# Per-batch weight projection with top-8 softmax router mixing and residual

A Trainium2 kernel in raw Bass, and a series of changes to it. Each change is traced through the code, then its result is given.

The kernel takes the 64 batches as 32 pairs through a software pipeline: each step transposes and routes a new pair, scores and normalises the pair before it, and projects and finishes the pair before that. Every step has eight slots, and four prologue steps, a loop of seven trips with four steps each, and two closing steps cover all pairs. The tensor engine transposes and scores with float32 operands and routes and projects with float32r operands; operands of the routing and projection matmuls are split into high and low parts, which the scalar, vector and gpsimd engines write. `scores_ps` holds `z_ps`, `logits_ps` and `kept_t_ps` in one PSUM bank, and `out_sb` first holds the raw weights and expert biases before it holds output. All order between engines and DMAs comes from hand-written semaphore waits, most of which count finished pieces, slots, pairs or batches.

## The reference

~~~python
import numpy as np
import jax
import jax.numpy as jnp
def _softmax(x, axis=-1):
    return jax.nn.softmax(x, axis=axis)
def _gelu(x):
    return jax.nn.gelu(x, approximate=True)
def _silu(x):
    return jax.nn.silu(x)
def _sigmoid(x):
    return jax.nn.sigmoid(x)
def _layernorm(x, axis=-1, eps=1e-05):
    m = jnp.mean(x, axis=axis, keepdims=True)
    v = jnp.var(x, axis=axis, keepdims=True)
    return (x - m) / jnp.sqrt(v + eps)
def _scatter_add(tgt, idx, src, axis=0):
    return tgt.at[idx].add(src)
def _segment_sum(src, seg, n):
    return jax.ops.segment_sum(src, seg, n)
kernel_name = 'mk_adaln_ffn_d1_seqx_r2_8be9c0'
def setup_inputs(seed: int=0):
    np.random.seed(seed)
    _w = jnp.asarray
    def _rec_inputs():
        import jax
        import jax.numpy as jnp
        _rk = jax.random.key(seed)
        x = -7.109e-05 + 0.9999 * jax.random.normal(jax.random.fold_in(_rk, 1), (64, 128, 2048), jnp.float32)
        _lenS = 128 - jax.random.randint(jax.random.fold_in(_rk, 7), (64,), 0, max(1, 128 // 4) + 1, jnp.int32)
        _lenS2 = 128 - jax.random.randint(jax.random.fold_in(_rk, 8), (64,), 0, max(1, 128 // 4) + 1, jnp.int32)
        itok_B_0_15 = jax.random.randint(jax.random.fold_in(_rk, 11), (64,), 0, 16, jnp.int32)
        return (x, itok_B_0_15)
    x, itok_B_0_15 = _rec_inputs()
    def _L0_cond_setup():
        import jax, jax.numpy as jnp
        import numpy as np
        B, C, T = (64, 128, 2048)
        S, D = (16, 128)
        key = jax.random.key(seed)
        k1, k2, k3 = jax.random.split(key, 3)
        x = jax.random.normal(k1, (B, C, T), dtype=jnp.float32)
        condition = jax.random.randint(k2, (B,), 0, S, dtype=jnp.int64)
        bound = float(np.sqrt(6.0 / C))
        weights = jax.random.uniform(k3, (S, C, D), dtype=jnp.float32, minval=-bound, maxval=bound)
        return {'x': x, 'condition': condition, 'weights': weights}
    _L0_cond_all = _L0_cond_setup()
    _L0_cond_in = {k: v for k, v in _L0_cond_all.items() if k in ('weights',)}
    del _L0_cond_all
    def _L0_ffn_setup():
        import jax, jax.numpy as jnp
        import numpy as np
        K_TOP = 8
        key = jax.random.key(seed)
        k1, k2, k3 = jax.random.split(key, 3)
        B, S, H, E = (4, 2048, 2048, 64)
        hidden_states = jax.random.normal(k1, (B, S, H), dtype=jnp.float32)
        router_weight = jax.random.normal(k2, (E, H), dtype=jnp.float32)
        router_bias = jnp.zeros((E,), dtype=jnp.float32)
        expert_bias = jax.random.normal(k3, (E, H), dtype=jnp.float32) * 0.1
        return {'hidden_states': hidden_states, 'router_weight': router_weight, 'router_bias': router_bias, 'expert_bias': expert_bias}
    _L0_ffn_all = _L0_ffn_setup()
    _L0_ffn_in = {k: v for k, v in _L0_ffn_all.items() if k in ('router_weight', 'router_bias', 'expert_bias')}
    del _L0_ffn_all
    return {'x': x, 'itok_B_0_15': itok_B_0_15, 'L0_cond_weights': _L0_cond_in['weights'], 'L0_ffn_router_weight': _L0_ffn_in['router_weight'], 'L0_ffn_router_bias': _L0_ffn_in['router_bias'], 'L0_ffn_expert_bias': _L0_ffn_in['expert_bias']}
def reference(x, itok_B_0_15, L0_cond_weights, L0_ffn_router_weight, L0_ffn_router_bias, L0_ffn_expert_bias):
    import jax
    import jax.numpy as jnp
    def _L0_cond_ref(x, condition, weights):
        import jax, jax.numpy as jnp
        import numpy as np
        B, C, T = (64, 128, 2048)
        S, D = (16, 128)
        W = weights[condition]
        return jnp.einsum('bct,bcd->bdt', x, W)
    def _L0_ffn_ref(hidden_states, router_weight, router_bias, expert_bias):
        import jax, jax.numpy as jnp
        import numpy as np
        K_TOP = 8
        B, S, H = hidden_states.shape
        E = router_weight.shape[0]
        T = B * S
        flat = hidden_states.reshape(T, H)
        logits = jnp.einsum('th,eh->te', flat, router_weight) + router_bias
        scores = jax.nn.softmax(logits, axis=-1)
        topk_w, topk_idx = jax.lax.top_k(scores, K_TOP)
        w_sum = topk_w.sum(axis=-1, keepdims=True)
        w_dense = jnp.zeros((T, E), dtype=scores.dtype).at[jnp.arange(T)[:, None], topk_idx].add(topk_w)
        bias_mix = jnp.einsum('te,eh->th', w_dense, expert_bias)
        out = flat * w_sum + bias_mix
        return out.reshape(B, S, H)
    x = x + _L0_ffn_ref(_L0_cond_ref(x, itok_B_0_15, L0_cond_weights), L0_ffn_router_weight, L0_ffn_router_bias, L0_ffn_expert_bias)
    return x
_drawn_inputs = setup_inputs
def setup_inputs(seed=0):
    import zlib
    import numpy as np
    out = dict(_drawn_inputs(seed))
    spreads = {'L0_ffn_router_bias': (0.0, 0.1)}
    factors = {}
    for name, (base, spread) in spreads.items():
        noise = np.random.default_rng([zlib.crc32(name.encode()), seed]).standard_normal(out[name].shape)
        drawn = base * np.exp(spread * noise) if base else spread * noise
        out[name] = jnp.asarray(drawn.astype(out[name].dtype))
    for name, factor in factors.items():
        out[name] = (out[name] * factor).astype(out[name].dtype)
    return out
~~~

## The kernel

This version passes the check below.

~~~python
from contextlib import ExitStack
import concourse.bass as bass
from concourse import mybir
F32 = mybir.dt.float32
F32R = mybir.dt.float32r
I32 = mybir.dt.int32
ALU = mybir.AluOpType
ACT = mybir.ActivationFunctionType
AX = mybir.AxisListType
P = 128
PIECE = 512
LOWEST = -3.0e38
XRING = 8
UNROLL = 4
def adaln_router(nc, x, condition, weights, router_weight, router_bias, expert_bias, out):
    B, C, T = x.shape
    S, _, D = weights.shape
    E = router_weight.shape[0]
    PIECES = T // PIECE
    SLOTS = 2 * PIECES
    BLOCKS = PIECE // P
    TB = T // P
    HALF = T // 2
    PH = PIECES // 2
    LOOPS = B // 2 // UNROLL - 1
    assert C == P and D == P and E == 64 and B % (2 * UNROLL) == 0 and PIECES == 4
    with ExitStack() as ctx:
        def sb(name, shape, dt=F32):
            return ctx.enter_context(nc.sbuf_tensor(name, shape, dt))
        def bank(name):
            return ctx.enter_context(nc.psum_tensor(name, [P, PIECE], F32))
        def sem(name):
            return ctx.enter_context(nc.semaphore(name))
        ident = sb("ident", [P, P])
        cond_sb = sb("cond_sb", [1, B], I32)
        bias_sb = sb("bias_sb", [P, E])
        router_hl = sb("router_hl", [P, TB, 2, E], F32R)
        expert_hl = sb("expert_hl", [P, T], F32R)
        w_all_hl = sb("w_all_hl", [P, 2, S, D], F32R)
        x_sb = sb("x_sb", [P, XRING, T])
        x_hi = sb("x_hi", [P, 2, T], F32R)
        x_lo = sb("x_lo", [P, 2, T], F32R)
        out_sb = sb("out_sb", [P, 2, T])
        w_sb = sb("w_sb", [P, 4, D])
        w_hl = sb("w_hl", [P, 8, 2, D], F32R)
        xt_hi = sb("xt_hi", [P, 2, BLOCKS, 2, P], F32R)
        xt_lo = sb("xt_lo", [P, 2, BLOCKS, 2, P], F32R)
        kept_t_hi = sb("kept_t_hi", [P, 2, 2, P], F32R)
        kept_t_lo = sb("kept_t_lo", [P, 2, 2, P], F32R)
        w_sum = sb("w_sum", [P, 2, 2])
        zt_sb = sb("zt_sb", [P, 2, P])
        z_sb = sb("z_sb", [P, 2, E])
        logits = sb("logits", [P, 2, E])
        rest = sb("rest", [P, 2, E])
        top8 = sb("top8", [P, 2, 8])
        neg_max = sb("neg_max", [P, 2])
        e_all = sb("e_all", [P, 2, E])
        e_rest = sb("e_rest", [P, 2, E])
        e_kept = sb("e_kept", [P, 2, E])
        sums = sb("sums", [P, 2, 2])
        inv_sums = sb("inv_sums", [P, 2, 2])
        kept_twice = sb("kept_twice", [P, 2, 2, E])
        w_all = out_sb[:, 0, :].rearrange("p (s d) -> p s d", s=S)
        expert_sb = out_sb[:, 1, :]
        router_sb = x_sb[0:E, XRING - 1, :]
        xt_ps = [bank(f"xt_ps{i}") for i in range(4)]
        p_ps = [bank(f"p_ps{i}") for i in range(2)]
        zt_ps = bank("zt_ps")
        scores_ps = bank("scores_ps")
        z_ps = scores_ps[:, 0:4 * E]
        logits_ps = scores_ps[:, 4 * E:6 * E]
        kept_t_ps = scores_ps[:, 0:2 * P]
        x_loaded = [sem(f"x_loaded{i}") for i in range(XRING)]
        out_stored = [sem(f"out_stored{i}") for i in range(2)]
        router_loaded = sem("router_loaded")
        w_loaded = sem("w_loaded")
        expert_loaded = sem("expert_loaded")
        bias_loaded = sem("bias_loaded")
        cond_loaded = sem("cond_loaded")
        ident_zero = sem("ident_zero")
        ident_ready = sem("ident_ready")
        router_in_ps = sem("router_in_ps")
        router_hi_ready = sem("router_hi_ready")
        router_ready = sem("router_ready")
        expert_hi_ready = sem("expert_hi_ready")
        expert_ready = sem("expert_ready")
        w_all_hi_ready = sem("w_all_hi_ready")
        w_all_ready = sem("w_all_ready")
        xt_in_ps = sem("xt_in_ps")
        xt_hi_ready = sem("xt_hi_ready")
        xt_lo_ready = sem("xt_lo_ready")
        p_ready = sem("p_ready")
        finished = sem("finished")
        routed = sem("routed")
        x_hi_ready = sem("x_hi_ready")
        x_lo_ready = sem("x_lo_ready")
        w_hl_ready = sem("w_hl_ready")
        w_ready = sem("w_ready")
        zt_ready = sem("zt_ready")
        z_in_ps = sem("z_in_ps")
        z_ready = sem("z_ready")
        logits_in_ps = sem("logits_in_ps")
        logits_ready = sem("logits_ready")
        top8_ready = sem("top8_ready")
        rest_ready = sem("rest_ready")
        neg_max_ready = sem("neg_max_ready")
        exp_ready = sem("exp_ready")
        e_kept_ready = sem("e_kept_ready")
        inv_ready = sem("inv_ready")
        kept_ready = sem("kept_ready")
        w_sum_ready = sem("w_sum_ready")
        kept_t_in_ps = sem("kept_t_in_ps")
        kept_t_hi_ready = sem("kept_t_hi_ready")
        kept_t_ready = sem("kept_t_ready")
        def is_loop(m):
            return not isinstance(m, int)
        def wait(eng, s, value):
            if is_loop(value) or value > 0:
                eng.wait_ge(s, value)
        def steps(eng, step):
            for j in range(-UNROLL, 0):
                i = UNROLL + j
                step(0, j, True, i >= 1, i >= 2)
            with eng.Fori(0, LOOPS) as m:
                for j in range(UNROLL):
                    step(m, j, True, True, True)
            step(LOOPS, 0, False, True, True)
            step(LOOPS, 1, False, False, True)
        def loads(m, o, r):
            return 16 * (m + (2 * o + r) // XRING + 1)
        block = ctx.enter_context(nc.Block())
        @block.sync
        def _(sp):
            def load(m, o, r):
                b = 8 * m + 2 * o + r
                wait(sp, finished, PIECES * (b - XRING + 1))
                place = (2 * o + r) % XRING
                sp.dma_start(x_sb[:, place, :], x[b, :, :]).then_inc(x_loaded[place], 16)
            def store(m, o, r):
                b = 8 * m + 2 * o + r
                for h in range(2):
                    sp.wait_ge(finished, PIECES * b + PH * (h + 1))
                    sp.dma_start(out[b, :, h * HALF:(h + 1) * HALF],
                                 out_sb[:, r, h * HALF:(h + 1) * HALF]).then_inc(out_stored[r], 16)
            sp.dma_start(router_sb, router_weight).then_inc(router_loaded, 16)
            load(0, 0, 0)
            load(0, 0, 1)
            sp.dma_start(cond_sb[:, :], condition).then_inc(cond_loaded, 16)
            sp.dma_start(w_all, weights.rearrange("s c d -> c s d")).then_inc(w_loaded, 16)
            load(0, 1, 0)
            load(0, 1, 1)
            sp.dma_start(bias_sb[:, :], router_bias.to_broadcast([P, E])).then_inc(bias_loaded, 16)
            for r in range(2):
                sp.dma_start(expert_sb[r * E:(r + 1) * E, :], expert_bias).then_inc(expert_loaded, 16)
            load(0, 2, 0)
            load(0, 2, 1)
            sp.wait_ge(router_in_ps, 1)
            for r in range(2):
                load(0, 3, r)
                store(0, 0, r)
            with sp.Fori(0, LOOPS) as m:
                for i in range(UNROLL, 2 * UNROLL):
                    for r in range(2):
                        load(m, i, r)
                        store(m, i - 3, r)
            for o in range(1, UNROLL):
                for r in range(2):
                    store(LOOPS, o, r)
            for s in out_stored:
                sp.wait_ge(s, 16 * B)
        @block.tensor
        def _(pe):
            def transposes(m, o, v):
                r, n = v % 2, v // 2
                if n == 0:
                    pe.wait_ge(x_loaded[(2 * o + r) % XRING], loads(m, o, r))
                wait(pe, xt_lo_ready, SLOTS * (4 * m + o) + v - 3)
                for q in range(BLOCKS):
                    c0 = n * PIECE + q * P
                    last = pe.transpose(xt_ps[v % 4][:, q * P:(q + 1) * P],
                                        x_sb[:, (2 * o + r) % XRING, c0:c0 + P], ident[:, :])
                last.then_inc(xt_in_ps, 1)
            def route(m, o, n):
                i = 4 * m + o
                if n == 0:
                    wait(pe, zt_ready, i)
                pe.wait_ge(xt_lo_ready, SLOTS * i + 2 * n + 2)
                for q in range(BLOCKS):
                    t = n * BLOCKS + q
                    for xt in (xt_hi, xt_lo):
                        last = pe.matmul(zt_ps[:, 0:2 * P],
                                         router_hl[:, t, :, :].rearrange("p a e -> p (a e)"),
                                         xt[:, n % 2, q, :, :].rearrange("p r c -> p (r c)"),
                                         start=(t == 0 and xt is xt_hi),
                                         stop=(t == TB - 1 and xt is xt_lo))
                last.then_inc(routed, 1)
            def turn_z(m, o):
                i = 4 * m + o
                wait(pe, kept_t_ready, i)
                wait(pe, logits_ready, i)
                pe.wait_ge(zt_ready, i + 1)
                for r in range(2):
                    last = pe.transpose(z_ps[:, r * 2 * E:(r + 1) * 2 * E], zt_sb[:, r, :], ident[:, :])
                last.then_inc(z_in_ps, 1)
            def score(m, o):
                i = 4 * m + o
                pe.wait_ge(w_ready, 2 * i + 2)
                pe.wait_ge(z_ready, i + 1)
                for r in range(2):
                    last = pe.matmul(logits_ps[:, r * E:(r + 1) * E], w_sb[:, (2 * o + r) % 4, :],
                                     z_sb[:, r, :], start=True, stop=True)
                last.then_inc(logits_in_ps, 1)
            def turn_kept(m, o):
                i = 4 * m + o
                pe.wait_ge(kept_ready, 2 * i + 2)
                for r in range(2):
                    last = pe.transpose(kept_t_ps[:, r * P:(r + 1) * P],
                                        kept_twice[:, r, :, :].rearrange("p a e -> p (a e)"), ident[:, :])
                last.then_inc(kept_t_in_ps, 1)
            def project(m, o, v):
                r, n = v // PIECES, v % PIECES
                b = 8 * m + 2 * o + r
                if n % PH == 0:
                    pe.wait_ge(x_lo_ready, 2 * b + n // PH + 1)
                wait(pe, finished, PIECES * b + n - 1)
                acc = p_ps[n % 2][:, :]
                cols = slice(n * PIECE, (n + 1) * PIECE)
                w = w_hl[:, (2 * o + r) % 8, :, :]
                if n == 0:
                    pe.wait_ge(w_hl_ready, b + 1)
                pe.matmul(acc, w[:, 0, :], x_hi[:, r, cols], start=True, stop=False)
                pe.matmul(acc, w[:, 0, :], x_lo[:, r, cols], start=False, stop=False)
                pe.matmul(acc, w[:, 1, :], x_hi[:, r, cols], start=False, stop=False)
                if v == 0:
                    pe.wait_ge(kept_t_ready, 4 * m + o + 1)
                pe.matmul(acc, kept_t_hi[:, o % 2, r, :], expert_hl[:, cols], start=False, stop=False)
                pe.matmul(acc, kept_t_lo[:, o % 2, r, :], expert_hl[:, cols],
                          start=False, stop=True).then_inc(p_ready, 1)
            pe.wait_ge(ident_ready, 1)
            pe.wait_ge(router_loaded, 16)
            for t in range(TB):
                q = t % (TB // 2)
                last = pe.transpose(p_ps[t // (TB // 2)][:, q * E:(q + 1) * E],
                                    router_sb[:, t * P:(t + 1) * P], ident[0:E, 0:E])
            last.then_inc(router_in_ps, 1)
            def step(m, j, new, mid, old):
                i = UNROLL + j
                for v in range(SLOTS):
                    if new:
                        transposes(m, i, v)
                    if mid and v == 3:
                        score(m, i - 1)
                    if mid and v == 7:
                        turn_kept(m, i - 1)
                    if old:
                        if i == 2 and v == 0:
                            pe.wait_ge(expert_ready, 1)
                        project(m, i - 2, v)
                    if mid and v == 1:
                        turn_z(m, i - 1)
                    if mid and v == 0:
                        route(m, i - 1, PIECES - 1)
                    if new and v in (2, 4, 6):
                        if i == 0 and v == 2:
                            pe.wait_ge(router_ready, 2)
                        route(m, i, v // 2 - 1)
            steps(pe, step)
        @block.scalar
        def _(act):
            def xt_high(m, o, v):
                r, n = v % 2, v // 2
                i = 4 * m + o
                act.wait_ge(xt_in_ps, SLOTS * i + v + 1)
                wait(act, routed, PIECES * i + n - 1)
                act.copy(xt_hi[:, n % 2, :, r, :],
                         xt_ps[v % 4][:, :].rearrange("p (q c) -> p q c", c=P)).then_inc(xt_hi_ready, 1)
            def x_high(m, o, r, h):
                b = 8 * m + 2 * o + r
                act.wait_ge(x_loaded[(2 * o + r) % XRING], loads(m, o, r))
                wait(act, p_ready, PIECES * (b - 1))
                cols = slice(h * HALF, (h + 1) * HALF)
                act.copy(x_hi[:, r, cols], x_sb[:, (2 * o + r) % XRING, cols]).then_inc(x_hi_ready, 1)
            def zt_copy(m, o):
                i = 4 * m + o
                act.wait_ge(routed, PIECES * (i + 1))
                act.copy(zt_sb[:, :, :], zt_ps[:, 0:2 * P].rearrange("p (r c) -> p r c", r=2)).then_inc(zt_ready, 1)
            def exponentials(m, o):
                i = 4 * m + o
                wait(act, inv_ready, i)
                act.wait_ge(neg_max_ready, i + 1)
                for r in range(2):
                    act.activation(e_all[:, r, :], logits[:, r, :], ACT.Exp, bias=neg_max[:, r:r + 1],
                                   accum_out=sums[:, 1, r:r + 1]).then_inc(exp_ready, 1)
                act.wait_ge(rest_ready, 2 * i + 2)
                for r in range(2):
                    act.activation(e_rest[:, r, :], rest[:, r, :], ACT.Exp,
                                   bias=neg_max[:, r:r + 1]).then_inc(exp_ready, 1)
            def kept_high(m, o):
                i = 4 * m + o
                wait(act, p_ready, SLOTS * (i - 1))
                act.wait_ge(kept_t_in_ps, i + 1)
                act.copy(kept_t_hi[:, o % 2, :, :],
                         kept_t_ps.rearrange("p (r c) -> p r c", r=2)).then_inc(kept_t_hi_ready, 1)
            act.wait_ge(router_in_ps, 1)
            for g in range(2):
                act.copy(router_hl[:, g * TB // 2:(g + 1) * TB // 2, 0, :],
                         p_ps[g][:, :].rearrange("p (t e) -> p t e", e=E)).then_inc(router_hi_ready, 1)
            def step(m, j, new, mid, old):
                i = UNROLL + j
                for v in range(SLOTS):
                    if mid and v == 1:
                        zt_copy(m, i - 1)
                    if new:
                        xt_high(m, i, v)
                    if mid and v == 7:
                        kept_high(m, i - 1)
                    if old and v in (0, 2):
                        x_high(m, i - 2, 1, v // 2)
                    if mid and v in (5, 6):
                        x_high(m, i - 1, 0, v - 5)
                    if mid and v == 4:
                        exponentials(m, i - 1)
            steps(act, step)
        @block.vector
        def _(dve):
            def xt_low(m, o, v):
                r, n = v % 2, v // 2
                dve.wait_ge(xt_hi_ready, SLOTS * (4 * m + o) + v + 1)
                dve.tensor_tensor(xt_lo[:, n % 2, :, r, :], xt_ps[v % 4][:, :].rearrange("p (q c) -> p q c", c=P),
                                  xt_hi[:, n % 2, :, r, :].bitcast(F32), ALU.subtract).then_inc(xt_lo_ready, 1)
            def z_sum(m, o):
                dve.wait_ge(z_in_ps, 4 * m + o + 1)
                dve.tensor_reduce(z_sb[:, :, :], z_ps.rearrange("p (r a e) -> p r e a", r=2, a=2),
                                  AX.X, ALU.add).then_inc(z_ready, 1)
            def add_bias(m, o):
                i = 4 * m + o
                dve.wait_ge(logits_in_ps, i + 1)
                wait(dve, exp_ready, 4 * i)
                dve.tensor_tensor(logits[:, :, :], logits_ps.rearrange("p (r e) -> p r e", r=2),
                                  bias_sb[:, :].unsqueeze(1).to_broadcast([P, 2, E]),
                                  ALU.add).then_inc(logits_ready, 1)
            def top(m, o):
                for r in range(2):
                    dve.max(top8[:, r, :], logits[:, r, :]).then_inc(top8_ready, 1)
                dve.wait_ge(top8_ready, 2 * (4 * m + o) + 2)
                dve.tensor_scalar(neg_max[:, :], top8[:, :, 0], -1.0, None,
                                  ALU.mult).then_inc(neg_max_ready, 1)
                for r in range(2):
                    dve.match_replace(rest[:, r, :], top8[:, r, :], logits[:, r, :],
                                      LOWEST).then_inc(rest_ready, 1)
            def keep(m, o):
                i = 4 * m + o
                dve.wait_ge(exp_ready, 4 * i + 4)
                for r in range(2):
                    dve.scalar_tensor_tensor(e_kept[:, r, :], e_all[:, r, :], 1.0, e_rest[:, r, :],
                                             ALU.mult, ALU.subtract,
                                             accum_out=sums[:, 0, r:r + 1]).then_inc(e_kept_ready, 1)
                dve.wait_ge(e_kept_ready, 2 * i + 2)
                dve.reciprocal(inv_sums[:, :, :], sums[:, :, :]).then_inc(inv_ready, 1)
            def norm(m, o):
                i = 4 * m + o
                wait(dve, kept_t_in_ps, i)
                dve.wait_ge(inv_ready, i + 1)
                for r in range(2):
                    dve.tensor_scalar(kept_twice[:, r, :, :],
                                      e_kept[:, r, :].unsqueeze(1).to_broadcast([P, 2, E]),
                                      inv_sums[:, 0, r:r + 1], None, ALU.mult).then_inc(kept_ready, 1)
                wait(dve, finished, SLOTS * (i - 1))
                dve.tensor_tensor(w_sum[:, o % 2, :], sums[:, 0, :], inv_sums[:, 1, :],
                                  ALU.mult).then_inc(w_sum_ready, 1)
            def kept_low(m, o):
                dve.wait_ge(kept_t_hi_ready, 4 * m + o + 1)
                dve.tensor_tensor(kept_t_lo[:, o % 2, :, :],
                                  kept_t_ps.rearrange("p (r c) -> p r c", r=2),
                                  kept_t_hi[:, o % 2, :, :].bitcast(F32), ALU.subtract).then_inc(kept_t_ready, 1)
            def finish(m, o, v):
                r, n = v // PIECES, v % PIECES
                cols = slice(n * PIECE, (n + 1) * PIECE)
                if v == 0:
                    dve.wait_ge(w_sum_ready, 4 * m + o + 1)
                if n == 0:
                    wait(dve, out_stored[r], 32 * (4 * m + o))
                dve.wait_ge(p_ready, SLOTS * (4 * m + o) + v + 1)
                dve.scalar_tensor_tensor(out_sb[:, r, cols], p_ps[n % 2][:, :], w_sum[:, o % 2, r:r + 1],
                                         x_sb[:, (2 * o + r) % XRING, cols],
                                         ALU.mult, ALU.add).then_inc(finished, 1)
            for g in range(2):
                dve.wait_ge(router_hi_ready, g + 1)
                dve.tensor_tensor(router_hl[:, g * TB // 2:(g + 1) * TB // 2, 1, :],
                                  p_ps[g][:, :].rearrange("p (t e) -> p t e", e=E),
                                  router_hl[:, g * TB // 2:(g + 1) * TB // 2, 0, :].bitcast(F32),
                                  ALU.subtract).then_inc(router_ready, 1)
            def step(m, j, new, mid, old):
                i = UNROLL + j
                for v in range(SLOTS):
                    if new:
                        xt_low(m, i, v)
                    if mid and v == 7:
                        kept_low(m, i - 1)
                    if mid and v == 2:
                        z_sum(m, i - 1)
                    if mid and v == 3:
                        if i == 1:
                            dve.wait_ge(bias_loaded, 16)
                        add_bias(m, i - 1)
                        dve.wait_ge(logits_ready, 4 * m + i)
                    if mid and v == 5:
                        keep(m, i - 1)
                    if old:
                        if i == 2 and v == 0:
                            dve.wait_ge(w_all_ready, 1)
                            dve.wait_ge(expert_ready, 1)
                        finish(m, i - 2, v)
                    if mid and v == 3:
                        top(m, i - 1)
                    if mid and v == 5:
                        norm(m, i - 1)
            steps(dve, step)
        @block.gpsimd
        def _(pool):
            pool.memset(ident[:, :], 0.0).then_inc(ident_zero, 1)
            pool.wait_ge(ident_zero, 1)
            pool.affine_select(out=ident[:, :], in_=ident[:, :], compare_op=ALU.not_equal, fill=1.0, base=0,
                               pattern=[[-1, P]], channel_multiplier=1).then_inc(ident_ready, 1)
            pool.wait_ge(w_loaded, 16)
            pool.tensor_copy(w_all_hl[:, 0, :, :], w_all).then_inc(w_all_hi_ready, 1)
            pool.wait_ge(w_all_hi_ready, 1)
            pool.tensor_tensor(w_all_hl[:, 1, :, :], w_all, w_all_hl[:, 0, :, :].bitcast(F32),
                               ALU.subtract).then_inc(w_all_ready, 1)
            pool.wait_ge(cond_loaded, 16)
            pool.wait_ge(w_all_ready, 1)
            def split_expert_bias():
                pool.wait_ge(expert_loaded, 32)
                pool.tensor_copy(expert_hl[:, :], expert_sb).then_inc(expert_hi_ready, 1)
                pool.wait_ge(expert_hi_ready, 1)
                pool.tensor_tensor(expert_hl[E:2 * E, :], expert_sb[E:2 * E, :],
                                   expert_hl[E:2 * E, :].bitcast(F32), ALU.subtract).then_inc(expert_ready, 1)
                pool.wait_ge(expert_ready, 1)
            def pick_weights(m, o, r):
                b = 8 * m + 2 * o + r
                w = w_hl[:, (2 * o + r) % 8, :, :]
                wait(pool, p_ready, PIECES * (b - 7))
                s = pool.value_load(cond_sb[0:1, bass.ds(b, 1)], min_val=0, max_val=S - 1)
                pool.tensor_copy(w, w_all_hl[:, :, bass.ds(s, 1), :].rearrange("p h a d -> p h (a d)")
                                 .bitcast(F32)).then_inc(w_hl_ready, 1)
                pool.wait_ge(w_hl_ready, b + 1)
                wait(pool, logits_in_ps, 4 * m + o - 1)
                pool.tensor_tensor(w_sb[:, (2 * o + r) % 4, :], w[:, 0, :].bitcast(F32),
                                   w[:, 1, :].bitcast(F32), ALU.add).then_inc(w_ready, 1)
            def x_low(m, o, r, h):
                b = 8 * m + 2 * o + r
                cols = slice(h * HALF, (h + 1) * HALF)
                pool.wait_ge(x_hi_ready, 2 * b + h + 1)
                pool.tensor_tensor(x_lo[:, r, cols], x_sb[:, (2 * o + r) % XRING, cols],
                                   x_hi[:, r, cols].bitcast(F32), ALU.subtract).then_inc(x_lo_ready, 1)
            def step(m, j, new, mid, old):
                i = UNROLL + j
                if old:
                    for h in range(2):
                        x_low(m, i - 2, 1, h)
                if new:
                    for r in range(2):
                        pick_weights(m, i, r)
                if i == 0:
                    split_expert_bias()
                if mid:
                    for h in range(2):
                        x_low(m, i - 1, 0, h)
            steps(pool, step)
_INS = ["x", "itok_B_0_15", "L0_cond_weights", "L0_ffn_router_weight", "L0_ffn_router_bias", "L0_ffn_expert_bias"]
def kernel(**inputs):
    import numpy as np
    import concourse.bacc as bacc
    from concourse.bass_utils import run_bass_kernel_spmd
    nc = bacc.Bacc("TRN2", target_bir_lowering=False, num_devices=1)
    arrays, aps = {}, []
    for name in _INS:
        a = np.ascontiguousarray(inputs[name])
        if a.ndim == 1:
            a = a.reshape(1, -1)
        arrays[name] = a
        aps.append(nc.dram_tensor(name, a.shape, mybir.dt.from_np(a.dtype), kind="ExternalInput").ap())
    shape = inputs["x"].shape
    aps.append(nc.dram_tensor("out", shape, F32, kind="ExternalOutput").ap())
    adaln_router(nc, *aps)
    r = run_bass_kernel_spmd(nc, [arrays], core_ids=[0])
    return r.results[0]["out"]
~~~

## The check

Each version is built for the chip and then run in the instruction-level simulator with its race detector on. The run must end, and the outputs must be finite and agree with the reference within bounds. A version can fail by a data race (a PSUM bank conflict among them), a semaphore race, a deadlock, NaN or inf, wrong values, a read of memory that it has not written, or a refusal by the build. The simulator fills memory that was never written with NaN and refuses most reads of bytes that still belong to an earlier tile.

## Change 1, to the kernel above

~~~diff
--- before.py
+++ after.py
@@ -248,10 +248,6 @@
                 for v in range(SLOTS):
                     if new:
                         transposes(m, i, v)
-                    if mid and v == 3:
-                        score(m, i - 1)
-                    if mid and v == 7:
-                        turn_kept(m, i - 1)
                     if old:
                         if i == 2 and v == 0:
                             pe.wait_ge(expert_ready, 1)
@@ -310,10 +306,10 @@
                 for v in range(SLOTS):
                     if mid and v == 1:
                         zt_copy(m, i - 1)
+                    if mid and v == 7:
+                        kept_high(m, i - 1)
                     if new:
                         xt_high(m, i, v)
-                    if mid and v == 7:
-                        kept_high(m, i - 1)
                     if old and v in (0, 2):
                         x_high(m, i - 2, 1, v // 2)
                     if mid and v in (5, 6):
~~~

The change removes the calls of `score` and `turn_kept` from the tensor engine's step and puts `kept_high` ahead of `xt_high` in the scalar engine's. Two things are to be checked: whether `logits_in_ps` and `kept_t_in_ps` reach the values that `add_bias` and `kept_high` wait for, and whether `xt_high` at `v == 7` can always be reached behind `kept_high`.

Only `score` raises `logits_in_ps` and only `turn_kept` raises `kept_t_in_ps`. The tensor engine's `step` held their only calls, so both semaphores stay at 0.

In the step with `i == 1` the vector engine finishes `xt_low` at slot 3, which brings `xt_lo_ready` to 12, and enters `add_bias` for pair 0, which waits for `logits_in_ps` 1. It stops there. `top` stands behind it, so `neg_max_ready` stays 0, and the scalar engine, past `xt_high` at slot 4, stops in `exponentials` at its wait for 1. The tensor engine reaches slot 6, where `route` of piece 2 waits for `xt_lo_ready` 14 against 12. The gpsimd engine waits in `x_low` for `x_hi_ready` 1, whose `x_high` stands at slot 5, and sync waits in `store` for `finished` 2. No engine is left to move.

`kept_high` at slot 7 would wait for `kept_t_in_ps` 1 against 0, so `xt_high` behind it cannot be reached either. The scalar engine has already stopped at slot 4.

Verdict: it deadlocks.

Result: the version deadlocked.

~~~text
DeadlockException: Deadlock detected!
simulate(): machine quiescent with 51 timeline(s) still parked — deadlock:
  core 0 I-1731: parked on DeviceAcquire { device: Engine { engine: Activation, component: WAIT_STAGE }, role: OTHER, parts: DeviceParts { mask: 65535, mode: 0 } }
  core 0 I-1731: parked on SemWait { wait: SyncWait { sync_type: semaphore, id: 141, ant_name: Some("neg_max_ready"), wait_mode: sem_ge_imm, wait_value: Some(1), wait_reg: None }, receive_overhead_ns: 8 }
  core 0 I-1732: parked on DeviceAcquire { device: Engine { engine: Activation, component: WAIT_STAGE }, role: OTHER, parts: DeviceParts { mask: 65535, mode: 0 } }
  core 0 I-1734: parked on DeviceAcquire { device: Engine { engine: Activation, component: WAIT_STAGE }, role: OTHER, parts: DeviceParts { mask: 65535, mode: 0 } }
[cut]
~~~

## Change 2, to the kernel above

~~~diff
--- before.py
+++ after.py
@@ -71,6 +71,7 @@
         logits_ps = scores_ps[:, 4 * E:6 * E]
         kept_t_ps = scores_ps[:, 0:2 * P]
         x_loaded = [sem(f"x_loaded{i}") for i in range(XRING)]
+        first_half_loaded = [sem(f"first_half_loaded{i}") for i in range(2)]
         out_stored = [sem(f"out_stored{i}") for i in range(2)]
         router_loaded = sem("router_loaded")
         w_loaded = sem("w_loaded")
@@ -126,6 +127,8 @@
                     step(m, j, True, True, True)
             step(LOOPS, 0, False, True, True)
             step(LOOPS, 1, False, False, True)
+        def first(m, o):
+            return not is_loop(m) and 4 * m + o == 0
         def loads(m, o, r):
             return 16 * (m + (2 * o + r) // XRING + 1)
         block = ctx.enter_context(nc.Block())
@@ -143,11 +146,13 @@
                     sp.dma_start(out[b, :, h * HALF:(h + 1) * HALF],
                                  out_sb[:, r, h * HALF:(h + 1) * HALF]).then_inc(out_stored[r], 16)
             sp.dma_start(router_sb, router_weight).then_inc(router_loaded, 16)
-            load(0, 0, 0)
-            load(0, 0, 1)
+            for h, landed in ((0, first_half_loaded), (1, x_loaded)):
+                for r in range(2):
+                    cols = slice(h * HALF, (h + 1) * HALF)
+                    sp.dma_start(x_sb[:, r, cols], x[r, :, cols]).then_inc(landed[r], 16)
+            load(0, 1, 0)
             sp.dma_start(cond_sb[:, :], condition).then_inc(cond_loaded, 16)
             sp.dma_start(w_all, weights.rearrange("s c d -> c s d")).then_inc(w_loaded, 16)
-            load(0, 1, 0)
             load(0, 1, 1)
             sp.dma_start(bias_sb[:, :], router_bias.to_broadcast([P, E])).then_inc(bias_loaded, 16)
             for r in range(2):
@@ -172,7 +177,9 @@
         def _(pe):
             def transposes(m, o, v):
                 r, n = v % 2, v // 2
-                if n == 0:
+                if first(m, o) and n == 0:
+                    pe.wait_ge(first_half_loaded[r], 16)
+                if n == (PH if first(m, o) else 0):
                     pe.wait_ge(x_loaded[(2 * o + r) % XRING], loads(m, o, r))
                 wait(pe, xt_lo_ready, SLOTS * (4 * m + o) + v - 3)
                 for q in range(BLOCKS):
@@ -308,6 +315,12 @@
             def step(m, j, new, mid, old):
                 i = UNROLL + j
                 for v in range(SLOTS):
+                    if i == 0 and v == 4:
+                        act.wait_ge(w_loaded, 16)
+                        act.copy(w_all_hl[:, 0, :, :], w_all).then_inc(w_all_hi_ready, 1)
+                    if i == 1 and v == 3:
+                        act.wait_ge(expert_loaded, 32)
+                        act.copy(expert_hl[:, :], expert_sb).then_inc(expert_hi_ready, 1)
                     if mid and v == 1:
                         zt_copy(m, i - 1)
                     if new:
@@ -393,6 +406,11 @@
             def step(m, j, new, mid, old):
                 i = UNROLL + j
                 for v in range(SLOTS):
+                    if i == 1 and v == 4:
+                        dve.wait_ge(expert_hi_ready, 1)
+                        dve.tensor_tensor(expert_hl[E:2 * E, :], expert_sb[E:2 * E, :],
+                                          expert_hl[E:2 * E, :].bitcast(F32),
+                                          ALU.subtract).then_inc(expert_ready, 1)
                     if new:
                         xt_low(m, i, v)
                     if mid and v == 7:
@@ -422,20 +440,11 @@
             pool.wait_ge(ident_zero, 1)
             pool.affine_select(out=ident[:, :], in_=ident[:, :], compare_op=ALU.not_equal, fill=1.0, base=0,
                                pattern=[[-1, P]], channel_multiplier=1).then_inc(ident_ready, 1)
-            pool.wait_ge(w_loaded, 16)
-            pool.tensor_copy(w_all_hl[:, 0, :, :], w_all).then_inc(w_all_hi_ready, 1)
             pool.wait_ge(w_all_hi_ready, 1)
             pool.tensor_tensor(w_all_hl[:, 1, :, :], w_all, w_all_hl[:, 0, :, :].bitcast(F32),
                                ALU.subtract).then_inc(w_all_ready, 1)
             pool.wait_ge(cond_loaded, 16)
             pool.wait_ge(w_all_ready, 1)
-            def split_expert_bias():
-                pool.wait_ge(expert_loaded, 32)
-                pool.tensor_copy(expert_hl[:, :], expert_sb).then_inc(expert_hi_ready, 1)
-                pool.wait_ge(expert_hi_ready, 1)
-                pool.tensor_tensor(expert_hl[E:2 * E, :], expert_sb[E:2 * E, :],
-                                   expert_hl[E:2 * E, :].bitcast(F32), ALU.subtract).then_inc(expert_ready, 1)
-                pool.wait_ge(expert_ready, 1)
             def pick_weights(m, o, r):
                 b = 8 * m + 2 * o + r
                 w = w_hl[:, (2 * o + r) % 8, :, :]
@@ -461,8 +470,6 @@
                 if new:
                     for r in range(2):
                         pick_weights(m, i, r)
-                if i == 0:
-                    split_expert_bias()
                 if mid:
                     for h in range(2):
                         x_low(m, i - 1, 0, h)
~~~

The change loads the first two `x` tiles in halves, and moves the high copies of `w_all_hl` and `expert_hl` to the scalar engine and the `expert_hl` subtraction to the vector engine. Two things are to be checked: whether every reader of the first halves in `x_sb` is ordered after `first_half_loaded`, and whether the new waits on `w_loaded`, `expert_loaded` and `expert_hi_ready` are met without a cycle.

The `h == 0` DMAs write columns 0 to 1023 of places 0 and 1 and raise `first_half_loaded[r]`. For pair 0 `transposes` waits for it at `n == 0`, which covers pieces 0 and 1; `x_loaded[r]` at 16 guards pieces 2 and 3. `x_high` of pair 0 waits only for `x_loaded[r]`, but the scalar engine runs it after `xt_high` of pair 0, whose `xt_in_ps` waits follow those transposes. `x_low` waits for `x_hi_ready`, and `finish` for `p_ready`, both downstream of `x_high`.

The loads behind `w_loaded` 16 and `expert_loaded` 32 are issued before sync's first wait. The scalar copies are emitted once each, at `i == 0` and `i == 1`, since later steps have `i` of 2 or more. The gpsimd subtraction reads `w_all_hl` after `w_all_hi_ready` 1. The vector engine's slot 4 wait for `expert_hi_ready` names a copy queued ahead of slot 3's `xt_high`, whose result its own slot 3 `xt_low` has already awaited. Its subtraction raises `expert_ready` before the `i == 2` waits, so no circle forms.

Verdict: it passes the check.

Result: the version passed the check.

## Change 3, to the kernel above

~~~diff
--- before.py
+++ after.py
@@ -248,16 +248,16 @@
                 for v in range(SLOTS):
                     if new:
                         transposes(m, i, v)
-                    if mid and v == 3:
-                        score(m, i - 1)
-                    if mid and v == 7:
-                        turn_kept(m, i - 1)
                     if old:
                         if i == 2 and v == 0:
                             pe.wait_ge(expert_ready, 1)
                         project(m, i - 2, v)
                     if mid and v == 1:
                         turn_z(m, i - 1)
+                    if mid and v == 2:
+                        score(m, i - 1)
+                    if mid and v == 6:
+                        turn_kept(m, i - 1)
                     if mid and v == 0:
                         route(m, i - 1, PIECES - 1)
                     if new and v in (2, 4, 6):
@@ -310,10 +310,10 @@
                 for v in range(SLOTS):
                     if mid and v == 1:
                         zt_copy(m, i - 1)
+                    if mid and v == 7:
+                        kept_high(m, i - 1)
                     if new:
                         xt_high(m, i, v)
-                    if mid and v == 7:
-                        kept_high(m, i - 1)
                     if old and v in (0, 2):
                         x_high(m, i - 2, 1, v // 2)
                     if mid and v in (5, 6):
~~~

The change moves `score` to `v == 2` and `turn_kept` to `v == 6`, both after `project`, and puts `kept_high` ahead of `xt_high` on the scalar engine. Two things are to be checked: whether `z_ready` and `kept_ready` can reach the awaited values without tensor work issued after `score` and `turn_kept`, and whether `kept_high` can finish before `xt_high` at `v == 7` without a cycle of waits.

At slot 2 `score` of pair `i - 1` needs `z_ready` from `z_sum`, which needs `z_in_ps` from `turn_z` at slot 1. On the vector engine `z_sum` follows `xt_low` through slot 2 and `finish` of slots 0 and 1. These need transposes 0 to 2, projects 0 and 1, and `routed` at `4i` from slot 0, all ahead of `score` in the tensor queue; `w_ready` comes from gpsimd's previous step. At slot 6 `turn_kept` needs `kept_ready` from `norm` at slot 5. What stands before `norm` needs `score`, transposes and projects through slot 5, and `routed` at `4i + 1` from `route` at slot 2, again all ahead.

`kept_high` waits for `kept_t_in_ps` at `i`, raised by that `turn_kept`, and for `p_ready` at `8(i - 2)`, from earlier steps. The chain to `turn_kept` uses `xt_high` only through slot 5. Slot 7's `transposes` waits for `xt_lo_ready` at `8i + 4`, which slot 3 supplies. So `kept_high` completes, `xt_high` follows, and `xt_low` and `kept_low` then run.

Verdict: it passes the check.

Result: the version passed the check.

## Change 4, on top of change 2

~~~diff
--- before.py
+++ after.py
@@ -177,9 +177,7 @@
         def _(pe):
             def transposes(m, o, v):
                 r, n = v % 2, v // 2
-                if first(m, o) and n == 0:
-                    pe.wait_ge(first_half_loaded[r], 16)
-                if n == (PH if first(m, o) else 0):
+                if n == 0:
                     pe.wait_ge(x_loaded[(2 * o + r) % XRING], loads(m, o, r))
                 wait(pe, xt_lo_ready, SLOTS * (4 * m + o) + v - 3)
                 for q in range(BLOCKS):
@@ -267,8 +265,8 @@
                         turn_z(m, i - 1)
                     if mid and v == 0:
                         route(m, i - 1, PIECES - 1)
-                    if new and v in (2, 4, 6):
-                        if i == 0 and v == 2:
+                    if new and v in ((2, 4, 6) if old else (3, 5, 7)):
+                        if i == 0 and v == 3:
                             pe.wait_ge(router_ready, 2)
                         route(m, i, v // 2 - 1)
             steps(pe, step)
~~~

The change makes `transposes` wait only on `x_loaded` at `n == 0` and moves `route` to slots 3, 5 and 7 in steps where `old` is false. Two things are to be checked: whether the first halves of `x_sb` places 0 and 1 have landed before `transposes` reads them, and whether `routed` reaches what `xt_high` awaits before the tensor engine needs the resulting `xt_lo_ready`.

For pair 0 sync issues the first halves of places 0 and 1, then the second halves. Of these DMAs only the second halves raise `x_loaded[r]`, and `transposes` waits for that at 16. Every one of these DMAs spans 128 partitions, so it runs on all 16 DMA engines through sync's rings. The Trainium skill's page "DMA: Bandwidth & Descriptors" states that each engine consumes its ring in order and that a semaphore increment lands only after every earlier write from that engine. Sixteen increments from sixteen engines therefore cover the first halves too.

`old` is false with `new` true only at `i` 0 and 1. There `route` of pieces 0, 1 and 2 stands at slots 3, 5 and 7 and waits for `xt_lo_ready` `8i + 2`, `8i + 4` and `8i + 6`. The first two need `xt_high` through slot 3, bounded by `routed` `4i`; the third needs slots 4 and 5, bounded by `4i + 1`, which piece 0 raises. `transposes` asks for at most `8i + 4`. `turn_kept`, ahead of piece 2, needs `xt_high` only through slot 5. `xt_high` at slots 6 and 7 needs `routed` `4i + 2`, which piece 1 raises at slot 5, and the tensor engine needs their `xt_lo_ready` only in the next step. No circle forms.

Verdict: it passes the check.

Result: the version passed the check.

## Change 5, on top of change 2

~~~diff
--- before.py
+++ after.py
@@ -267,8 +267,8 @@
                         turn_z(m, i - 1)
                     if mid and v == 0:
                         route(m, i - 1, PIECES - 1)
-                    if new and v in (2, 4, 6):
-                        if i == 0 and v == 2:
+                    if new and v in ((2, 4, 6) if old else (3, 5, 7)):
+                        if i == 0 and v == 3:
                             pe.wait_ge(router_ready, 2)
                         route(m, i, v // 2 - 1)
             steps(pe, step)
@@ -440,6 +440,8 @@
             pool.wait_ge(ident_zero, 1)
             pool.affine_select(out=ident[:, :], in_=ident[:, :], compare_op=ALU.not_equal, fill=1.0, base=0,
                                pattern=[[-1, P]], channel_multiplier=1).then_inc(ident_ready, 1)
+            pool.wait_ge(w_loaded, 16)
+            pool.tensor_copy(w_all_hl[:, 0, :, :], w_all).then_inc(w_all_hi_ready, 1)
             pool.wait_ge(w_all_hi_ready, 1)
             pool.tensor_tensor(w_all_hl[:, 1, :, :], w_all, w_all_hl[:, 0, :, :].bitcast(F32),
                                ALU.subtract).then_inc(w_all_ready, 1)
~~~

The change moves `route` to slots 3, 5 and 7 in steps where `old` is false, and adds a gpsimd copy of `w_all` into `w_all_hl[:, 0]`. Two things are to be checked: whether all writes of `w_all_hl[:, 0]` are ordered before its readers through `w_all_hi_ready`, and whether `routed` reaches what `xt_high` awaits without a cycle through `xt_lo_ready`.

In the version it starts from, the scalar engine copies `w_all` into `w_all_hl[:, 0, :, :]` at `i == 0`, slot 4, behind `act.wait_ge(w_loaded, 16)`. The added gpsimd lines wait for the same `w_loaded` 16 and copy into the same 2048 elements of all 128 partitions. Up to that copy gpsimd has waited only for `ident_zero`, which it raises itself, and for the DMA. It has awaited nothing that the scalar engine raises. One semaphore releases both copies and neither waits for the other, so two engines write the same bytes in no order: a data race.

`w_all_hi_ready` now rises to 2 while the subtraction waits for 1, which either copy meets, so that read is unguarded against the other copy as well. It stands behind the gpsimd copy, so the two writes clash first.

The moved `route` closes no circle. At `i` 0 and 1 piece 0 at slot 3 needs `xt_lo_ready` `8i + 2`, from slots 0 and 1, and its own `routed` increment releases `xt_high` at slot 4.

Verdict: it fails with a data race.

Result: the version failed with a data race.

~~~text
RaceCondition: Single-core race (core 0)
WRITE(w_all_hl) without proper synchronization with prior op WRITE(w_all_hl) which is Activation instruction #7, but this WRITE is only synchronized with Activation instructions through #0.
Prior Instruction I-1778 : ACT TensorCopy wait:S[w_loaded]>=16 out=[dt.float32r@w_all_hl_set:[[4096, 128], [1, 2048]]] in=[dt.float32@out_sb_set:[[4096, 128], [1, 2048]]]  update:S[w_all_hi_ready]++1
Current Instruction I-2995 :  PL TensorCopy wait:S[w_loaded]>=16 out=[dt.float32r@w_all_hl_set:[[4096, 128], [1, 2048]]] in=[dt.float32@out_sb_set:[[4096, 128], [1, 2048]]]  update:S[w_all_hi_ready]++1
~~~
